# A change to a kernel

A Trainium2 kernel in Tile for eight cores. Each change is traced through the code before it is run; then its result is given, and at the end why.

## The inputs

From the reference program:

~~~python
kernel_name = 'mk_xattn_seq_d2_seqx_r4_68b0c5'
~~~

The reference program's inputs, by name, type and shape, before any split over the cores:

~~~text
x: bfloat16 [32, 128, 1024]
ctx_4096: bfloat16 [32, 128, 1024]
L0_xattn_wq_rgb: bfloat16 [128, 128]
L0_xattn_wk_rgb: bfloat16 [128, 128]
L0_xattn_wv_rgb: bfloat16 [128, 128]
L0_xattn_wq_point: bfloat16 [128, 128]
L0_xattn_wk_point: bfloat16 [128, 128]
L0_xattn_wv_point: bfloat16 [128, 128]
L0_xattn_proj_r2p: bfloat16 [128, 128]
L0_xattn_proj_p2r: bfloat16 [128, 128]
L1_xattn_Wq: bfloat16 [128, 128]
L1_xattn_bq: bfloat16 [128]
L1_xattn_Wk: bfloat16 [128, 128]
L1_xattn_bk: bfloat16 [128]
L1_xattn_Wv: bfloat16 [128, 128]
L1_xattn_bv: bfloat16 [128]
L1_xattn_Wo: bfloat16 [128, 128]
L1_xattn_bo: bfloat16 [128]
L1_xattn_gn_w: bfloat16 [128]
L1_xattn_gn_b: bfloat16 [128]
~~~

## The kernel

This version passes the check below.

~~~python
import concourse.bass as bass
import concourse.tile as tile
from concourse import mybir
from concourse.libnrt import PhysicalAddress, get_dma_mask_from_physical, logical_to_physical_core_id
BF = mybir.dt.bfloat16
F32 = mybir.dt.float32
AF = mybir.ActivationFunctionType
ALU = mybir.AluOpType
AX = mybir.AxisListType
GROUP = [list(range(8))]
POOL, SP = mybir.EngineType.Pool, mybir.EngineType.SP
PE, DVE, ACT = mybir.EngineType.PE, mybir.EngineType.DVE, mybir.EngineType.Activation
NB, C, L, D = 4, 128, 1024, 16
NEG = -1.0e30
EPS = 1e-5
TRACE = (0, 1, 2, 3)
EARLY = (0,)
PREFILL = ()
SCHEDULE = """
f@512 f@512 f@512 f@512 f@512 0.ya 0.yb 0.yae@V 0.ybe@V 0.xa bq@V 0.GYa 0.xae@V W1 0.GYb hi@V W1e@A 0.xb lo@V
1.M12 0.GXa mh@V 0.xbe@A 0.gye@V 0.M12 W2 0.sbke@V 0.VV 0.M1 0.GXb W2e@A 0.vse@V 0.M2 0.gxe@V 0.S3 1.yt 0.r3@V
0.UU 0.e3@A 0.GXX 1.yte@V 0.ue@A 1.xt 0.gxxe@A 0.c3@V 0.S12 0.n3@A W3 1.xte@V 1.GY W3e@A 0.r12@V 1.GX 1.gye@V
0.e2@A 1.sbke@V P 0.DD 0.e1@A 2.yt 0.cb@V 0.dde@V Pe@A 0.ca@V 0.nb@V 0.Q0 1.gxe@A 0.N0 0.na@V 0.QQ 2.yte@V 1.UU
0.BA 0.qqe@A 0.BB 1.VV 2.xt 0.bbe@A 0.c1e@V 1.vse@V 1.ue@A 0.N1 0.cLe@V 1.M1 0.c1p@V 2.xte@A 1.M2 0.c1q@V 1.S12
0.nte@V 1.S3 2.GY 1.r12@V 1.r3@V 0.ZZ 1.e1@A 2.gye@V 0.O0 1.e3@A 0.s0@V 0.t1@V 1.e2@A 1.ca@V 2.VV 0.tt@V 0.O1
0.v0@A 1.cb@V 1.c3@V 0.AV 1.nb@V 1.na@A 1.n3@V 1.Q0 2.GX 0.v1@A 0.nv@V 0.dwe@V 2.sbke@V 0.ln@A 1.BA 2.vse@V
1.DD 1.BB 1.GXX 0.rs@A 2.gxe@V 1.dde@A 0.sce@V 1.bbe@A 0.bie@V 1.QQ 1.N0 1.gxxe@A 0.E0@V 2.UU 1.qqe@A 3.yt
1.c1e@V 2.ue@V 1.N1 2.M1 3.yte@A 1.cLe@V 2.M2 1.nte@V 2.S3 3.Q0 2.M12 2.S12 1.c1q@V 1.c1p@V 2.r3@V 1.ZZ 2.r12@V
2.e3@A 1.O0 1.t1@V 2.e2@A 1.s0@V 1.tt@V 1.O1 2.e1@A 2.cb@V 2.c3@V 1.AV 2.nb@V 2.n3@A 2.ca@V 3.GY 1.nv@V 1.dwe@V
1.ln@A 2.DD 2.na@V 3.xt 3.gye@A 2.dde@V 1.rs@A 1.bie@V 2.BA 2.BB 3.VV 1.sce@V 2.GXX 2.bbe@A 3.vse@V 1.E1@A
1.E0@V 2.Q0 2.QQ 3.M12 2.qqe@A 3.xte@V 3.M1 2.gxxe@A 2.N0 2.N1 2.c1e@V 2.nte@V 3.GX 2.cLe@V 2.c1p@V 2.c1q@V
3.sbke@V 2.ZZ 3.gxe@A 3.M2 3.UU 2.t1@V 3.S3 2.O0 2.s0@V 3.ue@A 2.tt@V 3.S12 3.r3@V 2.AV 3.r12@V 3.e3@A 2.O1
2.nv@V 3.e2@A 3.c3@V 2.dwe@V 3.GXX 3.n3@V 2.ln@A 3.cb@V 3.e1@A 3.DD 3.nb@V 2.rs@A 3.dde@A 3.ca@V 2.bie@V
3.gxxe@A 3.QQ 3.na@A 2.sce@V 3.N0 2.E0@V 2.E1@A 3.BA 3.BB 3.qqe@A 3.bbe@V 3.c1e@V 3.N1 3.cLe@V 3.c1p@V 3.c1q@V
3.nte@V 3.O0 3.ZZ 3.O1 3.t1@V 3.s0@V 3.tt@V 3.AV 3.dwe@V 3.nv@V 3.ln@A 3.rs@A 3.sce@V 3.bie@V 3.E0@V 3.E1@A
"""
def input_shard_spec():
    s = (("core_a", "core_b", "hbm"), None, None)
    return {"x": s, "ctx_4096": s}
def route(arm, r):
    phys = logical_to_physical_core_id(arm.logical - arm.logical % 8 + r, arm.node_id_4)
    pa = PhysicalAddress.from_phys(phys, node_id=arm.node_id_4)
    return dict(pid=pa.pnc, routing_id=pa.rid, dma_engine_mask=get_dma_mask_from_physical(arm.pa.phys, phys))
ARRIVALS = (
    ((1,), (2,), (4, 3), (5,), (6,), (7,)),
    ((1,), (2,), (3, 4), (5, 6), (7,)),
    ((1, 2), (3, 4, 5), (6, 7)),
    ((1, 2), (3, 4, 5), (6, 7)),
)
def sem_of(b, r):
    return sum(map(len, ARRIVALS[:b])) + next(i for i, g in enumerate(ARRIVALS[b]) if r in g)
def col(ap):
    return ap.rearrange("(p o) -> p o", o=1)
def row(ap):
    return ap.rearrange("(o p) -> o p", o=1)
def flat2(ap):
    return ap.rearrange("p a c -> p (a c)")
def kernel(tc, ins, outs):
    nc = tc.nc
    x, y, out = ins["x"], ins["ctx_4096"], outs[0]
    L0 = lambda n: ins["L0_xattn_" + n]
    L1 = lambda n: ins["L1_xattn_" + n]
    s1, s3 = D ** -0.5, C ** -0.5
    V, S, T, G, Y = nc.vector, nc.scalar, nc.tensor, nc.gpsimd, nc.sync
    with (
        tc.sbuf_pool(name="const", bufs=1) as cp,
        tc.sbuf_pool(name="io", bufs=1) as io,
        tc.sbuf_pool(name="junk", bufs=2) as jp,
        tc.psum_pool(name="pst", bufs=2) as pst,
        tc.psum_pool(name="psc", bufs=6) as psc,
    ):
        yt = [io.tile([C, L], BF, name=f"y{b}") for b in range(NB)]
        xt = [io.tile([C, L], BF, name=f"x{b}") for b in range(NB)]
        ot = [io.tile([C, L], BF, name=f"o{b}") for b in range(NB)]
        recv = [[io.tile([C, L], BF, name=f"recv{b}_{r}") for r in range(1, 8)] for b in range(NB)]
        xyT = [cp.tile([C, 8, 258], BF, name=f"xyT{i}") for i in range(NB)]
        warm = cp.tile([C, 512], BF, name="warm")
        V.memset(warm[:], 0.0)
        for t in xyT:
            V.memset(t[:, :, 128:129], 1.0)
        ident = cp.tile([C, C], BF, name="ident")
        G.memset(ident[:], 1.0)
        G.affine_select(out=ident[:], in_=ident[:], pattern=[[-1, C]], compare_op=ALU.is_equal, fill=0.0, base=0, channel_multiplier=1)
        W = {}
        def load(eng, name, src):
            t = cp.tile([C, C], BF, name="w_" + name)
            eng.dma_start(out=t[:], in_=src)
            W[name] = t
        bqc = cp.tile([C, 1], BF, name="bqc")
        bqL = cp.tile([C, 1], F32, name="bqL")
        bqb = cp.tile([C, C], BF, name="bqb")
        bkb = cp.tile([C, C], BF, name="bkb")
        bvc = cp.tile([C, 1], BF, name="bvc")
        prm = cp.tile([C, 3], BF, name="prm")
        S.preload_act_table_set("natural_log_exp_and_others")
        for t, src in ((yt[0], y), (xt[0], x)):
            for q, h in ((Y, slice(0, 512)), (S, slice(512, 1024))):
                q.dma_start(out=t[:, h], in_=src[0, :, h])
        load(Y, "wq", L1("Wq")[:, :])
        load(S, "wk", L1("Wk")[:, :])
        G.dma_start(out=bqc[:], in_=col(L1("bq")))
        G.dma_start(out=bkb[:], in_=row(L1("bk")).broadcast_to([C, C]))
        G.dma_start(out=bqb[:], in_=row(L1("bq")).broadcast_to([C, C]))
        load(Y, "wqr", L0("wq_rgb")[:, :])
        load(Y, "wkr", L0("wk_rgb")[:, :])
        load(Y, "wkp", L0("wk_point")[:, :])
        load(Y, "wqp", L0("wq_point")[:, :])
        Y.dma_start(out=yt[1][:], in_=y[1])
        Y.dma_start(out=xt[1][:], in_=x[1])
        load(Y, "wo", L1("Wo")[:, :])
        load(Y, "wv", L1("Wv")[:, :])
        load(Y, "pp", L0("proj_p2r")[:, :])
        load(Y, "pr", L0("proj_r2p")[:, :])
        load(Y, "wvp", L0("wv_point")[:, :])
        load(Y, "wvr", L0("wv_rgb")[:, :])
        for b in range(2, NB):
            Y.dma_start(out=yt[b][:], in_=y[b])
            Y.dma_start(out=xt[b][:], in_=x[b])
        maskb = cp.tile([C, 8, 16], BF, name="maskb")
        G.memset(maskb[:], 0.0)
        G.affine_select(out=maskb[:], in_=maskb[:], pattern=[[-16, 8], [0, 16]], compare_op=ALU.is_ge, fill=NEG, base=0, channel_multiplier=1)
        G.affine_select(out=maskb[:], in_=maskb[:], pattern=[[16, 8], [0, 16]], compare_op=ALU.is_ge, fill=NEG, base=15, channel_multiplier=-1)
        mrow = flat2(maskb[:])
        G.dma_start(out=bvc[:], in_=col(L1("bv")))
        for i, n in enumerate(["bo", "gn_w", "gn_b"]):
            G.dma_start(out=prm[:, i:i + 1], in_=col(L1(n)))
        avg = cp.tile([C, C], F32, name="avg")
        G.memset(avg[:], 1.0 / (C * L))
        epsc = cp.tile([C, 1], F32, name="epsc")
        G.memset(epsc[:], EPS)
        ii = cp.tile([C, 2, C], BF, name="ii")
        for i in range(2):
            G.tensor_copy(out=ii[:, i, :], in_=ident[:])
        prm32 = cp.tile([C, 3], F32, name="prm32")
        G.tensor_copy(out=prm32[:], in_=prm[:])
        bo32, gw32, gb32 = (prm32[:, i:i + 1] for i in range(3))
        mhi = cp.tile([C, C], BF, name="mhi")
        klo = cp.tile([C, C], BF, name="klo")
        hi = cp.tile([C, C], BF, name="hi")
        def group(*mms):
            for p, q in zip(mms, mms[1:]):
                tc.add_manual_dep(q.ins, p.ins.name, mybir.DependencyInfo(mybir.DependencyClass.NoSync, mybir.DependencyReason.DATA), reason="bank order")
        def mm(out, lhsT, rhs, start=False, stop=True):
            return T.matmul(out=out, lhsT=lhsT, rhs=rhs, start=start, stop=stop, skip_group_check=True)
        def bank():
            return psc.tile([C, 512], F32, name="psc", tag="psc")
        def tbank():
            return pst.tile([C, 8, C], BF, name="psT", tag="psT")
        def copy(eng, out, in_):
            (S.copy if eng == "A" else V.tensor_copy)(out=out, in_=in_)
        def scaled(eng, out, in_, k):
            if eng == "A":
                S.mul(out=out, in_=in_, mul=k)
            else:
                V.tensor_scalar(out=out, in0=in_, scalar1=k, scalar2=None, op0=ALU.mult)
        K = {}
        WG = dict(W1=("wq", "wk"), W2=("wqr", "wkr", "wqp", "wkp"), W3=("pp", "pr", "wo", "wv"))
        for names in WG.values():
            t = cp.tile([C, len(names), C], BF, name="wT_" + names[0])
            K[names[0]] = t
            for i, n in enumerate(names):
                K[n + "T"] = t[:, i, :]
        wvP = cp.tile([C, 2, C], BF, name="wvP")
        class Const:
            pass
        for g, names in WG.items():
            def pe(self, eng, g=g, names=names):
                ps = tbank()
                setattr(self, "ps" + g, ps)
                for i, n in enumerate(names):
                    T.transpose(out=ps[:, i, :], in_=W[n][:], identity=ident[:])
            def ev(self, eng, g=g, names=names):
                copy(eng, K[names[0]][:], getattr(self, "ps" + g)[:, 0:len(names), :])
            setattr(Const, g, pe)
            setattr(Const, g + "e", ev)
        class Consts(Const):
            def __init__(self):
                self.dps = bank()
            def f(self, eng):
                T.matmul(out=self.dps[:, 0:int(eng)], lhsT=warm[:, 0:128], rhs=warm[:, 0:int(eng)], start=True, stop=True)
            def bq(self, eng):
                V.tensor_scalar(out=bqL[:], in0=bqc[:], scalar1=L * s3, scalar2=None, op0=ALU.mult)
            def hi(self, eng):
                V.tensor_scalar(out=hi[:], in0=bkb[:], scalar1=bqL[:], scalar2=None, op0=ALU.mult)
            def lo(self, eng):
                V.scalar_tensor_tensor(out=klo[:], in0=bkb[:], scalar=bqL[:], in1=hi[:], op0=ALU.mult, op1=ALU.subtract)
            def mh(self, eng):
                V.tensor_tensor(out=mhi[:], in0=mrow, in1=hi[:], op=ALU.add)
            def P(self, eng):
                self.pps = bank()
                T.matmul(out=self.pps[:, 0:128], lhsT=K["wvT"], rhs=W["pp"][:], start=True, stop=True)
                T.matmul(out=self.pps[:, 128:256], lhsT=K["wvT"], rhs=W["pr"][:], start=True, stop=True)
            def Pe(self, eng):
                copy(eng, flat2(wvP[:]), self.pps[:, 0:256])
        class Batch:
            def __init__(self, b):
                self.b, self.yx = b, xyT[b]
                t = lambda shape, dt, n: cp.tile(shape, dt, name=f"{n}{b}")
                self.gy, self.gx = (t([C, 129], BF, n) for n in ("gy", "gx"))
                self.gxxs, self.vs, self.sbk, self.dd = (t([C, C], BF, n) for n in ("gxx", "vs", "sbk", "dd"))
                self.u, self.bb, self.qq, self.nt = (t([C, 2, C], BF, n) for n in ("u", "bb", "qq", "nt"))
                self.a, self.an = (t([C, 3, C], BF, n) for n in ("a", "an"))
                self.c1, self.cL, self.c2, self.cc, self.tmp = (t([C, 1], F32, n)[:] for n in ("c1", "cL", "c2", "cc", "tmp"))
                self.nm, self.r, self.ri, self.stt = (t([C, 3], F32, n) for n in ("nm", "r", "ri", "stt"))
                self.fin = t([C, 8], F32, "fin")
                self.n1, self.n2 = self.nt[:, 0, :], self.nt[:, 1, :]
                self.sx, self.sy = self.gx[:, 128:129], self.gy[:, 128:129]
                self.t = {}
                self.o = [None, None]
                self.ob = None
                self.qmm = []
            def tr(self, key, src, lo, hi):
                ps = self.t[key] = tbank()
                for k in range(lo, hi):
                    T.transpose(out=ps[:, k - lo, :], in_=src[:, k * C:(k + 1) * C], identity=ident[:])
            def tre(self, eng, key, base, lo, hi):
                copy(eng, self.yx[:, lo:hi, base:base + 128], self.t[key][:, 0:hi - lo, :])
            def yt(self, eng): self.tr("yt", yt[self.b], 0, 8)
            def xt(self, eng): self.tr("xt", xt[self.b], 0, 8)
            def yte(self, eng): self.tre(eng, "yt", 0, 0, 8)
            def xte(self, eng): self.tre(eng, "xt", 129, 0, 8)
            def ya(self, eng): self.tr("ya", yt[self.b], 0, 4)
            def yb(self, eng): self.tr("yb", yt[self.b], 4, 8)
            def xa(self, eng): self.tr("xa", xt[self.b], 0, 4)
            def xb(self, eng): self.tr("xb", xt[self.b], 4, 8)
            def yae(self, eng): self.tre(eng, "ya", 0, 0, 4)
            def ybe(self, eng): self.tre(eng, "yb", 0, 4, 8)
            def xae(self, eng): self.tre(eng, "xa", 129, 0, 4)
            def xbe(self, eng): self.tre(eng, "xb", 129, 4, 8)
            def gram(self, ps, l, r0, r1, lo=0, hi=8):
                for k in range(lo, hi):
                    T.matmul(out=ps[:, 0:r1 - r0], lhsT=self.yx[:, k, l:l + 128], rhs=self.yx[:, k, r0:r1], start=k == 0, stop=k == 7)
            def GY(self, eng):
                self.gps = bank()
                self.gram(self.gps, 0, 0, 129)
            def GYa(self, eng):
                self.gps = bank()
                self.gram(self.gps, 0, 0, 129, 0, 4)
            def GYb(self, eng): self.gram(self.gps, 0, 0, 129, 4, 8)
            def gye(self, eng):
                scaled(eng, self.gy[:], self.gps[:, 0:129], s3)
            def sbke(self, eng):
                if eng == "A":
                    S.activation(out=self.sbk[:], in_=bkb[:], func=AF.Copy, scale=self.sy)
                else:
                    V.tensor_scalar(out=self.sbk[:], in0=bkb[:], scalar1=self.sy, scalar2=None, op0=ALU.mult)
            def GX(self, eng):
                self.xps = bank()
                self.gram(self.xps, 129, 0, 129)
            def GXa(self, eng):
                self.xps = bank()
                self.gram(self.xps, 129, 0, 129, 0, 4)
            def GXb(self, eng): self.gram(self.xps, 129, 0, 129, 4, 8)
            def gxe(self, eng):
                scaled(eng, self.gx[:], self.xps[:, 0:129], s3)
            def GXX(self, eng):
                self.xxps = bank()
                self.gram(self.xxps, 129, 129, 257)
            def gxxe(self, eng):
                scaled(eng, self.gxxs[:], self.xxps[:, 0:128], s3)
            def M1(self, eng):
                self.s3 = bank()
                T.matmul(out=self.s3[:, 0:128], lhsT=ident[:], rhs=klo[:], start=True, stop=False)
                T.matmul(out=self.s3[:, 0:128], lhsT=ident[:], rhs=mhi[:], start=False, stop=False)
            def M2(self, eng):
                T.matmul(out=self.s3[:, 0:128], lhsT=K["wqT"], rhs=self.sbk[:], start=False, stop=False)
            def VV(self, eng):
                self.vps = bank()
                T.matmul(out=self.vps[:, 0:128], lhsT=self.gy[:, 0:128], rhs=K["wqT"], start=True, stop=True)
            def vse(self, eng):
                V.scalar_tensor_tensor(out=self.vs[:], in0=bqb[:], scalar=self.sy, in1=self.vps[:, 0:128], op0=ALU.mult, op1=ALU.add)
            def S3(self, eng):
                T.matmul(out=self.s3[:, 0:128], lhsT=self.vs[:], rhs=K["wkT"], start=False, stop=True)
            def UU(self, eng):
                self.ups = bank()
                T.matmul(out=self.ups[:, 0:256], lhsT=self.gx[:, 0:128], rhs=flat2(K["wqr"][:, 0:2, :]), start=True, stop=True)
            def ue(self, eng):
                scaled(eng, flat2(self.u[:]), self.ups[:, 0:256], s1 / s3)
            def M12(self, eng):
                self.s12 = bank()
                self.ms = [mm(self.s12[:, 0:128], ident[:], mrow, start=True), mm(self.s12[:, 128:256], ident[:], mrow)]
            def S12(self, eng):
                group(*self.ms, mm(self.s12[:, 0:128], self.u[:, 0, :], K["wkpT"]), mm(self.s12[:, 128:256], K["wqpT"], self.u[:, 1, :]))
            def r3(self, eng):
                V.tensor_reduce(out=self.nm[:, 2:3], in_=self.s3[:, 0:128], axis=AX.X, op=ALU.max, negate=True)
            def r12(self, eng):
                V.tensor_reduce(out=self.nm[:, 0:2], in_=self.s12[:, 0:256].rearrange("p (a c) -> p a c", a=2), axis=AX.X, op=ALU.max, negate=True)
            def soft(self, i, ps):
                S.activation(out=self.a[:, i, :], in_=ps, func=AF.Exp, bias=self.nm[:, i:i + 1], scale=1.0, accum_out=self.r[:, i:i + 1])
            def e3(self, eng): self.soft(2, self.s3[:, 0:128])
            def e1(self, eng): self.soft(0, self.s12[:, 0:128])
            def e2(self, eng): self.soft(1, self.s12[:, 128:256])
            def norm(self, eng, i):
                if eng == "A":
                    S.activation(out=self.an[:, i, :], in_=self.a[:, i, :], func=AF.Copy, scale=self.ri[:, i:i + 1])
                else:
                    V.tensor_scalar(out=self.an[:, i, :], in0=self.a[:, i, :], scalar1=self.ri[:, i:i + 1], scalar2=None, op0=ALU.mult)
            def c3(self, eng): V.reciprocal(out=self.ri[:, 2:3], in_=self.r[:, 2:3])
            def c12(self, eng): V.reciprocal(out=self.ri[:, 0:2], in_=self.r[:, 0:2])
            def ca(self, eng): V.reciprocal(out=self.ri[:, 0:1], in_=self.r[:, 0:1])
            def cb(self, eng): V.reciprocal(out=self.ri[:, 1:2], in_=self.r[:, 1:2])
            def n3(self, eng): self.norm(eng, 2)
            def na(self, eng): self.norm(eng, 0)
            def nb(self, eng): self.norm(eng, 1)
            def DD(self, eng):
                self.dps = bank()
                T.matmul(out=self.dps[:, 0:128], lhsT=self.an[:, 2, :], rhs=K["woT"], start=True, stop=True)
            def dde(self, eng):
                copy(eng, self.dd[:], self.dps[:, 0:128])
            def BA(self, eng):
                self.bps = bank()
                self.ba = mm(self.bps[:, 0:128], self.an[:, 0, :], W["wvp"][:], start=True)
            def BB(self, eng):
                group(self.ba, mm(self.bps[:, 128:256], self.an[:, 1, :], W["wvr"][:]))
            def bbe(self, eng):
                copy(eng, flat2(self.bb[:]), self.bps[:, 0:256])
            def Q0(self, eng):
                self.qps = bank()
                self.qmm = [mm(self.qps[:, 0:256], ident[:], flat2(K["pp"][:, 0:2, :]), start=True)]
            def QQ(self, eng):
                pre = bool(self.qmm)
                if not pre:
                    self.qps = bank()
                group(
                    *self.qmm,
                    mm(self.qps[:, 0:128], wvP[:, 0, :], self.dd[:], start=not pre),
                    mm(self.qps[:, 128:256], wvP[:, 1, :], self.dd[:]),
                    mm(self.qps[:, 256:257], self.dd[:], bvc[:]),
                )
            def qqe(self, eng):
                if self.qmm:
                    copy(eng, flat2(self.qq[:]), self.qps[:, 0:256])
                else:
                    V.tensor_tensor(out=flat2(self.qq[:]), in0=self.qps[:, 0:256], in1=flat2(K["pp"][:, 0:2, :]), op=ALU.add)
            def c1e(self, eng):
                V.tensor_tensor(out=self.c1, in0=self.qps[:, 256:257], in1=bo32, op=ALU.add)
            def cLe(self, eng):
                V.tensor_scalar(out=self.cL, in0=self.c1, scalar1=float(L), scalar2=None, op0=ALU.mult)
            def N0(self, eng):
                self.nps = bank()
                pre = [mm(self.nps[:, 0:256], ident[:], flat2(ii[:]), start=True)] if self.b in PREFILL else []
                self.nmm = pre + [mm(self.nps[:, 0:128], W["wv"][:], self.dd[:], start=not pre), mm(self.nps[:, 128:256], W["wv"][:], self.dd[:])]
                group(*self.nmm)
            def N1(self, eng):
                group(
                    self.nmm[-1],
                    mm(self.nps[:, 0:128], self.bb[:, 1, :], self.qq[:, 1, :]),
                    mm(self.nps[:, 128:256], self.bb[:, 0, :], self.qq[:, 0, :]),
                )
            def nte(self, eng):
                if self.b in PREFILL:
                    copy(eng, flat2(self.nt[:]), self.nps[:, 0:256])
                else:
                    V.tensor_tensor(out=flat2(self.nt[:]), in0=self.nps[:, 0:256], in1=flat2(ii[:]), op=ALU.add)
            def ZZ(self, eng):
                self.zps = z = bank()
                if self.b in TRACE:
                    gxy = self.gx[:, 0:128]
                    group(
                        mm(z[:, 128:256], gxy, self.n1, start=True),
                        mm(z[:, 0:1], self.n1, self.sx),
                        mm(z[:, 128:256], gxy, self.n1),
                        mm(z[:, 0:1], self.n2, self.sy),
                        mm(z[:, 128:256], self.gy[:, 0:128], self.n2),
                        mm(z[:, 256:384], self.gxxs[:], self.n1),
                    )
                else:
                    T.matmul(out=z[:, 0:1], lhsT=self.n1, rhs=self.sx, start=True, stop=False)
                    T.matmul(out=z[:, 0:1], lhsT=self.n2, rhs=self.sy, start=False, stop=True)
            def s0(self, eng):
                V.scalar_tensor_tensor(out=self.stt[:, 0:1], in0=self.zps[:, 0:1], scalar=1.0 / s3, in1=self.cL, op0=ALU.mult, op1=ALU.add)
            def c1p(self, eng):
                V.tensor_scalar(out=self.c2, in0=self.c1, scalar1=2.0 / s3, scalar2=None, op0=ALU.mult)
            def c1q(self, eng):
                V.tensor_tensor(out=self.cc, in0=self.c1, in1=self.cL, op=ALU.mult)
            def t1(self, eng):
                V.tensor_scalar(out=self.tmp, in0=self.zps[:, 0:1], scalar1=self.c2, scalar2=self.cc, op0=ALU.mult, op1=ALU.add)
            def tt(self, eng):
                junk = jp.tile([C, 2, C], BF, name="junk")
                V.tensor_tensor_reduce(out=junk[:], in0=self.zps[:, 128:384].rearrange("p (a c) -> p a c", a=2), in1=self.nt[:, ::-1, :], scale=1.0 / s3, scalar=self.tmp, op0=ALU.mult, op1=ALU.add, accum_out=self.stt[:, 1:2])
            def om(self, h):
                ps = self.o[h] = bank()
                sl = slice(h * 512, (h + 1) * 512)
                T.matmul(out=ps[:], lhsT=self.n1, rhs=xt[self.b][:, sl], start=True, stop=False)
                T.matmul(out=ps[:], lhsT=self.n2, rhs=yt[self.b][:, sl], start=False, stop=True)
            def O0(self, eng): self.om(0)
            def O1(self, eng): self.om(1)
            def sq(self, h):
                junk = jp.tile([C, 512], BF, name="junksq")
                S.activation(out=junk[:], in_=self.o[h][:], func=AF.Square, bias=self.c1, scale=1.0, accum_out=self.stt[:, 1 + h:2 + h])
            def q0(self, eng): self.sq(0)
            def q1(self, eng): self.sq(1)
            def AV(self, eng):
                T.matmul(out=self.zps[:, 400:402], lhsT=avg[:], rhs=self.stt[:, 0:2], start=True, stop=True)
                if self.b not in TRACE:
                    mm(self.zps[:, 401:402], avg[:], self.stt[:, 2:3])
                self.mean, self.e2 = self.zps[:, 400:401], self.zps[:, 401:402]
                self.nvar, self.lnv, self.rstd, self.dw, self.sc, self.bi = (self.fin[:, i:i + 1] for i in range(6))
            def nv(self, eng):
                V.tensor_scalar(out=self.nvar, in0=self.mean, scalar1=self.mean, scalar2=self.e2, op0=ALU.mult, op1=ALU.subtract)
            def ln(self, eng):
                S.activation(out=self.lnv, in_=self.nvar, func=AF.Ln, scale=-1.0, bias=epsc[:])
            def dwe(self, eng):
                V.tensor_scalar(out=self.dw, in0=self.c1, scalar1=self.mean, scalar2=gw32, op0=ALU.subtract, op1=ALU.mult)
            def rs(self, eng):
                S.activation(out=self.rstd, in_=self.lnv, func=AF.Exp, scale=-0.5)
            def sce(self, eng):
                V.tensor_scalar(out=self.sc, in0=self.rstd, scalar1=gw32, scalar2=None, op0=ALU.mult)
            def bie(self, eng):
                V.tensor_scalar(out=self.bi, in0=self.rstd, scalar1=self.dw, scalar2=gb32, op0=ALU.mult, op1=ALU.add)
            def early(self, eng, h):
                if self.ob is None:
                    self.ob = cp.tile([C, L], BF, name=f"ob{self.b}")
                copy(eng, self.ob[:, h * 512:(h + 1) * 512], self.o[h][:])
            def v0(self, eng): self.early(eng, 0)
            def v1(self, eng): self.early(eng, 1)
            def E0(self, eng):
                n = L if self.b in EARLY else 512
                src = self.ob if self.b in EARLY else self.o[0]
                V.tensor_scalar(out=ot[self.b][:, 0:n], in0=src[:, 0:n], scalar1=self.sc, scalar2=self.bi, op0=ALU.mult, op1=ALU.add)
            def E1(self, eng):
                S.activation(out=ot[self.b][:, 512:1024], in_=self.o[1][:], func=AF.Identity, bias=self.bi, scale=self.sc)
        consts = Consts()
        batches = [Batch(b) for b in range(NB)]
        with tc.manual_schedule(engines={PE, DVE, ACT}):
            for item in SCHEDULE.split():
                item, _, eng = item.partition("@")
                b, _, step = item.rpartition(".")
                getattr(batches[int(b)] if b else consts, step)(eng)
        flat = [t[:] for row_ in recv for t in row_]
        with tc.collective(replica_groups=GROUP, shared_outs=flat, sems=sum(map(len, ARRIVALS))) as cc:
            for arm in tc.SwitchCoreId([POOL, SP], n=128):
                me = arm.logical % 8
                if me == 0:
                    cc.wait_entry_barrier(synchronizes=[])
                    masks = {r: bin(get_dma_mask_from_physical(logical_to_physical_core_id(arm.logical + r, arm.node_id_4), arm.pa.phys)).count("1") for r in range(1, 8)}
                    for b in range(NB):
                        nc.sync.dma_start(out=out[b], in_=ot[b][:])
                        for g in ARRIVALS[b]:
                            cc.wait_inc(cc.sems[sem_of(b, g[0])], sum(masks[r] for r in g), acquire=[recv[b][r - 1][:] for r in g])
                            for r in g:
                                nc.sync.dma_start(out=out[r * NB + b], in_=recv[b][r - 1][:])
                else:
                    for b in range(NB):
                        cc.remote_dma(recv[b][me - 1][:], ot[b][:], remote_sem=cc.sems[sem_of(b, me)], **route(arm, 0))
~~~

## The check

Each version is built for the chip and then run in the instruction-level simulator with its race detector on. The run must end, and the outputs must be finite and agree with the reference within bounds. A version can fail by a data race, a semaphore race, a deadlock, NaN or inf, wrong values, a read of memory that it has not written, or a refusal by the build. The simulator fills memory that was never written with NaN and refuses most reads of bytes that still belong to an earlier tile. Tile gives a tile its slot at its first write; tiles of one tag take their slots in the order in which the code first writes them, while other ready work may be reordered; a deadlock over slots is found when the kernel is built.

## Change 1, to the kernel above

~~~diff
--- before.py
+++ after.py
@@ -31,8 +31,9 @@
 1.E0@V 2.Q0 2.QQ 3.M12 2.qqe@A 3.xte@V 3.M1 2.gxxe@A 2.N0 2.N1 2.c1e@V 2.nte@V 3.GX 2.cLe@V 2.c1p@V 2.c1q@V
 3.sbke@V 2.ZZ 3.gxe@A 3.M2 3.UU 2.t1@V 3.S3 2.O0 2.s0@V 3.ue@A 2.tt@V 3.S12 3.r3@V 2.AV 3.r12@V 3.e3@A 2.O1
 2.nv@V 3.e2@A 3.c3@V 2.dwe@V 3.GXX 3.n3@V 2.ln@A 3.cb@V 3.e1@A 3.DD 3.nb@V 2.rs@A 3.dde@A 3.ca@V 2.bie@V
-3.gxxe@A 3.QQ 3.na@A 2.sce@V 3.N0 2.E0@V 2.E1@A 3.BA 3.BB 3.qqe@A 3.bbe@V 3.c1e@V 3.N1 3.cLe@V 3.c1p@V 3.c1q@V
-3.nte@V 3.O0 3.ZZ 3.O1 3.t1@V 3.s0@V 3.tt@V 3.AV 3.dwe@V 3.nv@V 3.ln@A 3.rs@A 3.sce@V 3.bie@V 3.E0@V 3.E1@A
+3.gxxe@A 3.QQ 3.na@A 2.sce@V 3.N0 2.E0@V 2.E1@A 3.BA 3.BB g@512 g@512 3.qqe@A 3.bbe@V 3.c1e@V 3.N1 3.cLe@V
+g@512 3.c1p@V 3.c1q@V 3.nte@V 3.O0 3.ZZ 3.O1 3.t1@V 3.s0@V 3.tt@V g@512 3.AV 3.dwe@V 3.nv@V 3.ln@A 3.rs@A
+3.sce@V 3.bie@V 3.E0@V 3.E1@A
 """
 def input_shard_spec():
     s = (("core_a", "core_b", "hbm"), None, None)
@@ -41,14 +42,7 @@
     phys = logical_to_physical_core_id(arm.logical - arm.logical % 8 + r, arm.node_id_4)
     pa = PhysicalAddress.from_phys(phys, node_id=arm.node_id_4)
     return dict(pid=pa.pnc, routing_id=pa.rid, dma_engine_mask=get_dma_mask_from_physical(arm.pa.phys, phys))
-ARRIVALS = (
-    ((1,), (2,), (4, 3), (5,), (6,), (7,)),
-    ((1,), (2,), (3, 4), (5, 6), (7,)),
-    ((1, 2), (3, 4, 5), (6, 7)),
-    ((1, 2), (3, 4, 5), (6, 7)),
-)
-def sem_of(b, r):
-    return sum(map(len, ARRIVALS[:b])) + next(i for i, g in enumerate(ARRIVALS[b]) if r in g)
+ARRIVALS = (1, 2, 4, 3, 5, 6, 7)
 def col(ap):
     return ap.rearrange("(p o) -> p o", o=1)
 def row(ap):
@@ -178,6 +172,8 @@
                 self.dps = bank()
             def f(self, eng):
                 T.matmul(out=self.dps[:, 0:int(eng)], lhsT=warm[:, 0:128], rhs=warm[:, 0:int(eng)], start=True, stop=True)
+            def g(self, eng):
+                T.matmul(out=bank()[:, 0:int(eng)], lhsT=warm[:, 0:128], rhs=warm[:, 0:int(eng)], start=True, stop=True)
             def bq(self, eng):
                 V.tensor_scalar(out=bqL[:], in0=bqc[:], scalar1=L * s3, scalar2=None, op0=ALU.mult)
             def hi(self, eng):
@@ -428,7 +424,7 @@
                 b, _, step = item.rpartition(".")
                 getattr(batches[int(b)] if b else consts, step)(eng)
         flat = [t[:] for row_ in recv for t in row_]
-        with tc.collective(replica_groups=GROUP, shared_outs=flat, sems=sum(map(len, ARRIVALS))) as cc:
+        with tc.collective(replica_groups=GROUP, shared_outs=flat, sems=len(ARRIVALS)) as cc:
             for arm in tc.SwitchCoreId([POOL, SP], n=128):
                 me = arm.logical % 8
                 if me == 0:
@@ -436,10 +432,9 @@
                     masks = {r: bin(get_dma_mask_from_physical(logical_to_physical_core_id(arm.logical + r, arm.node_id_4), arm.pa.phys)).count("1") for r in range(1, 8)}
                     for b in range(NB):
                         nc.sync.dma_start(out=out[b], in_=ot[b][:])
-                        for g in ARRIVALS[b]:
-                            cc.wait_inc(cc.sems[sem_of(b, g[0])], sum(masks[r] for r in g), acquire=[recv[b][r - 1][:] for r in g])
-                            for r in g:
-                                nc.sync.dma_start(out=out[r * NB + b], in_=recv[b][r - 1][:])
+                        for r in ARRIVALS:
+                            cc.wait_inc(cc.sems[r - 1], masks[r], acquire=[recv[b][r - 1][:]])
+                            nc.sync.dma_start(out=out[r * NB + b], in_=recv[b][r - 1][:])
                 else:
                     for b in range(NB):
-                        cc.remote_dma(recv[b][me - 1][:], ot[b][:], remote_sem=cc.sems[sem_of(b, me)], **route(arm, 0))
+                        cc.remote_dma(recv[b][me - 1][:], ot[b][:], remote_sem=cc.sems[me - 1], **route(arm, 0))
~~~

### Trace

1. The hunks, in order.
 - SCHEDULE tail: four `g@512` items enter the PE order, two after `3.BB`, one after `3.cLe`, one before `3.AV`. They touch pool `psc` (tag "psc", 6 slots).
 - ARRIVALS becomes the flat tuple `(1, 2, 4, 3, 5, 6, 7)`, and `sem_of` is removed.
 - A method `g` is added to `Consts`: one matmul from `warm` into a fresh `bank()`.
 - `sems=` goes from the sum of group lengths to `len(ARRIVALS)`.
 - Receiver: one wait per sender and batch, on `cc.sems[r - 1]`, for `masks[r]`, acquiring one `recv` tile.
 - Senders: all four remote DMAs name `cc.sems[me - 1]`.

2. Parsing of the new item. `"g@512".partition("@")` gives item "g" and eng "512". `"g".rpartition(".")` gives b = "" and step "g", so the call is `consts.g("512")`. The loop `for g, names in WG.items()` puts only W1, W1e and so on onto `Const`, so its variable does not replace the method. Closed.

3. Legality and data of the matmul. The operands are `warm[:, 0:128]` and `warm[:, 0:512]`, both BF in SBUF; the output is [128, 512] F32, which is 2048 bytes, exactly one bank. `V.memset(warm[:], 0.0)` precedes, and `f` reads the same bytes. `start=True` clears written bits over one bank. Could that bank hold another open group, such as `3.nps` between `3.N0` and `3.N1`? `bank()` gives a separate tile of one whole bank, and the language keeps two live tiles in different banks. The clear stays inside g's own bank. Closed.

4. Do the PSUM slots deadlock? First writes in `psc` near the end run 2.O0, 2.O1, 3.GXX, 3.DD, 3.N0, 3.BA, g, g, g, 3.O0, 3.ZZ, 3.O1, g.
 - At the first g, `3.qps` (from the early `3.Q0`), `3.nps` and `3.bps` are live, three slots.
 - `2.o` is released by `2.E0@V` and `2.E1@A`, both listed before `3.BA`. `3.xxps` is released by `3.gxxe@A` and `3.dps` by `3.dde@A`, also earlier. `2.zps` is last read by `2.nv` and `2.dwe`, earlier still.
 - Two g tiles make at most five.

5. The third g comes after `3.N1`. `3.qqe` and `3.c1e` have been listed, so `qps` can go; `bps` goes after `bbe`. Live are `nps` and g, then O0, ZZ and O1 join, at most five. The last g comes after `3.nte`; live are o0, zps, o1 and g, four. None of the releases these tiles need lies behind a g on an engine that waits for that g. The slots close.

6. Is the last g a bank collision with `3.tt@V`, which reads `zps`? It writes its own tile in another bank. `3.AV` then writes `zps` columns 400:402, as before. The g tiles have no reader, and neither has the `dps` written by the `f` items, so no stale value reaches an output. Closed.

7. Semaphore indices. Values of `r` are 1..7, so `r - 1` is 0..6, and there are 7 semaphores. Sender `me` uses `me - 1`, the same number. In bounds.

8. Totals. Sender r raises its semaphore by `masks[r]` per DMA, four times. Receiver waits for `masks[r]` in b = 0, 1, 2, 3. Every increment has a wait and every wait an increment, so no hang arises from a shortage. `out[r * NB + b]` still gets `recv[b][r - 1]` for every pair: first trip r = 1, b = 0 writes out[4] from recv[0][0]; a middle trip r = 3, b = 2 writes out[14] from recv[2][2]; last r = 7, b = 3 writes out[31] from recv[3][6]. Whether `wait_inc` keeps a running total or subtracts is not printed; either reading gives the same count.

9. Which increments can meet the first wait? Before the change, `sem_of(b, r)` began at `sum(map(len, ARRIVALS[:b]))`: offsets 0, 6, 11, 14, in all 17 semaphores. A semaphore belonged to one batch. Where two senders shared one, as (4, 3) did, the wait asked for the sum of both and acquired both tiles, so only a complete set could satisfy it.

10. After the change, sender 1 runs
 `cc.remote_dma(recv[b][me - 1][:], ot[b][:], remote_sem=cc.sems[me - 1], ...)`
 for b = 0, 1, 2, 3 on semaphore 0. Does anything hold DMA 1 until DMA 0 has landed? The sender has no wait on an arrival, and no acknowledgement comes back. DMA 1 depends on `ot[1]`, written by `1.E0` and `1.E1`; nothing in that chain reads the completion of DMA 0. `recv[0]` and `recv[1]` are different tiles, so there is no memory dependency between them either.

11. Do per-engine orders rescue it? `masks[r]` is the count of set bits in the DMA engine mask, so the count is one per engine. If a mask has m > 1 engines, the threshold m can be reached with one engine having posted for b = 0 and b = 1 while another has not finished b = 0. The Trainium skill, in its page on DMA, states this case: engines finish independently, and two DMAs in flight sharing one semaphore let the wait for the first pass before its data has fully landed; it asks for one semaphore per in-flight slot, not one per stream. With a mask of one engine, strongly ordered increments would keep order; the function that makes the mask is not printed. Counting bits in the code suggests more than one.

12. Does time help? `ot[1]` becomes ready later than `ot[0]`, so the usual run may deliver in order and give right values. That is timing, not ordering, and the race detector judges ordering. The receiver's wait for b = 0 on semaphore 0 can be met by increments of the b = 1 DMA, and the b = 1 increments are not ordered after that wait. If it does pass early, `nc.sync.dma_start(out=out[4], in_=recv[0][0][:])` reads bytes still arriving, which is the memory side of the same fault.

13. Weighing. The dummy matmuls are harmless: slots, banks, operands and names all close. Counts and indices match, so a hang or a bounds fault is not expected. The one open fault is the reuse of one semaphore per sender over four unacknowledged DMAs, where increments from different DMAs can meet one wait. It may depend on masks of more than one engine, and it depends on the detector covering remote increments. The forecast is a semaphore race, ahead of any data race that follows from it.

Verdict before the run: it fails with a semaphore race (chance of passing: 32 in 100).

### Result

The version failed with a semaphore race.

~~~text
concourse.bass_interp.WorkerRaceCondition: Worker process crashed during simulation: 1 (exit code 1)
Worker 1 raised bass_rust.SemaphoreRace: SP (I-5178) waits for semaphore $101 collective_0_88 >= 16, which can be met by core 1 (I-958) (incremented it to 16) and also by core 1 (I-961) (incremented it to 64): on hardware the wait may pass after either.
~~~

## Trying a fix

Steps 10 to 12 found this. Core 1's four DMAs share `cc.sems[me - 1]`; at 16 apiece, I-958 reaching 16 is likely batch 0 and I-961 reaching 64 batch 3, while SP's I-5178 asks 16. Each batch and sender pair needs its own semaphore.

~~~diff
--- before.py
+++ after.py
@@ -425,5 +425,5 @@
                 getattr(batches[int(b)] if b else consts, step)(eng)
         flat = [t[:] for row_ in recv for t in row_]
-        with tc.collective(replica_groups=GROUP, shared_outs=flat, sems=len(ARRIVALS)) as cc:
+        with tc.collective(replica_groups=GROUP, shared_outs=flat, sems=NB * len(ARRIVALS)) as cc:
             for arm in tc.SwitchCoreId([POOL, SP], n=128):
                 me = arm.logical % 8
@@ -434,7 +434,7 @@
                         nc.sync.dma_start(out=out[b], in_=ot[b][:])
                         for r in ARRIVALS:
-                            cc.wait_inc(cc.sems[r - 1], masks[r], acquire=[recv[b][r - 1][:]])
+                            cc.wait_inc(cc.sems[b * len(ARRIVALS) + r - 1], masks[r], acquire=[recv[b][r - 1][:]])
                             nc.sync.dma_start(out=out[r * NB + b], in_=recv[b][r - 1][:])
                 else:
                     for b in range(NB):
-                        cc.remote_dma(recv[b][me - 1][:], ot[b][:], remote_sem=cc.sems[me - 1], **route(arm, 0))
+                        cc.remote_dma(recv[b][me - 1][:], ot[b][:], remote_sem=cc.sems[b * len(ARRIVALS) + me - 1], **route(arm, 0))
~~~

Index b * 7 + r - 1 runs from 0 to 27 over 28 semaphores, alike on both sides. Each receives one DMA and one wait for its full count, so no later DMA can meet that wait. The dummy matmuls, tiles and output rows stay as traced. The new risk is the semaphore total, 28 where the passing kernel used 17; the chip has 256 per core, so a refusal by the build is possible but unlikely. Chance of passing: 88 in 100.

The patched version passed the check.

The run confirms that a semaphore per batch and sender ends the race, and that 28 semaphores are accepted; nothing was run on a chip. The patch cures the fault. It gives up the drop to 7 semaphores and keeps the flat `ARRIVALS`, the waits per sender and the `g@512` items. "Each batch and sender pair needs its own semaphore" is too strong: the first kernel passes with senders 4 and 3 of batch 0 on one, the wait asking for both counts.

## Why change 1 failed

The deciding rule is the race detector's, settled from the tools' source: a remote increment that a wait for at least a count did not count is reported when nothing orders it after that wait or after the increments that the wait counted, whether it lands before or after the wait. `cc.wait_inc` only declares the count, nothing goes back to the sender, and the sender does not wait for one DMA to land before it issues the next. Before the change, `sem_of` kept each semaphore to one batch, so every increment on it was counted by its one wait.

On a chip, as the message says, the wait may pass after either; nothing was run on a chip.

The trace in hindsight. The forecast was right. Steps 9 and 10 decided it, and they hold. Recounted: 6 + 5 + 3 + 3 = 17 semaphores before the change, offsets 0, 6, 11, 14, 7 after it, and 28 in the patched version; out[4], out[14] and out[31] agree with `r * NB + b`.

Step 11 guessed that a mask has more than one engine, since the mask function is not printed; the 16 in the message fits that. The report needs the later increments to be ordered neither after the wait nor after the increments that it counted; the run does not show whether a mask of one engine would have given the second order, so the dependence that step 13 names stays open. Step 8 left open whether counts accumulate; the climb to 64 fits a running total. Step 13's doubt whether the detector covers remote increments is settled too. The dummy matmuls were not reported, and the patched version passes with them in place.

To carry over. When remote sends of several batches are moved onto one semaphore per sender, check whether anything orders the sender's later increments after the receiver's earlier wait, or after the increments which that wait counts; either is enough, and matching totals show neither.
